# A change to a kernel

A Trainium2 kernel in raw Bass. Each change is traced through the code before it is run; then its result is given, and at the end why.

## The inputs

From the reference program:

~~~python
kernel_name = 'mk_prb_d1_jaxref_r4_9d34b8'
_drawn_inputs = setup_inputs
def setup_inputs(seed: int=0):
    np.random.seed(seed)
    _w = jnp.asarray
    def _L0_attn_setup():
        import jax, jax.numpy as jnp
        import numpy as np
        B, L, C, H, W = (4, 1024, 256, 16, 128)
        D = C // H
        STRIDE = W // 2
        def _local_attention(x, w_qkv, b_qkv, w_out, b_out):
            b, l, c = x.shape
            pad = -l % W
            x = jnp.pad(x, ((0, 0), (0, pad), (0, 0)))
            lp = l + pad
            qkv = (x @ w_qkv + b_qkv).reshape(b, lp, 3, H, D).transpose(2, 0, 3, 1, 4)
            q, k, v = (qkv[0], qkv[1], qkv[2])
            nw = (lp - W) // STRIDE + 1
            idx = jnp.arange(nw)[:, None] * STRIDE + jnp.arange(W)[None, :]
            qw = q[:, :, idx, :]
            kw = k[:, :, idx, :]
            vw = v[:, :, idx, :]
            scores = jnp.einsum('bhnqd,bhnkd->bhnqk', qw, kw) / jnp.sqrt(jnp.float32(D))
            probs = jax.nn.softmax(scores, axis=-1)
            ow = jnp.einsum('bhnqk,bhnkd->bhnqd', probs, vw)
            o = ow.transpose(0, 2, 3, 1, 4).reshape(b, nw * W, c)
            o = o @ w_out + b_out
            return o[:, :l, :]
        key = jax.random.key(seed)
        k0, k1, k2 = jax.random.split(key, 3)
        s = 0.02
        return {'x': jax.random.normal(k0, (B, L, C), jnp.float32), 'w_qkv': jax.random.normal(k1, (C, 3 * C), jnp.float32) * s, 'b_qkv': jnp.zeros((3 * C,), jnp.float32), 'w_out': jax.random.normal(k2, (C, C), jnp.float32) * s, 'b_out': jnp.zeros((C,), jnp.float32)}
    _L0_attn_in = _L0_attn_setup()
    def _L0_ffn_setup():
        import jax, jax.numpy as jnp
        import numpy as np
        TOP_K = 2
        key = jax.random.key(seed)
        k1, k2, k3, k4 = jax.random.split(key, 4)
        B, T, D, H, E = (2, 512, 256, 512, 8)
        x = jax.random.normal(k1, (B, T, D), dtype=jnp.float32)
        w12 = jax.random.normal(k2, (E, 2 * H, D), dtype=jnp.float32) * D ** (-0.5)
        w3 = jax.random.normal(k3, (E, D, H), dtype=jnp.float32) * H ** (-0.5)
        gate_w = jax.random.normal(k4, (E, D), dtype=jnp.float32) * D ** (-0.5)
        return {'x': x, 'w12': w12, 'w3': w3, 'gate_w': gate_w}
    _L0_ffn_in = _L0_ffn_setup()
    _d = {'L0_attn_x': _L0_attn_in['x'], 'L0_attn_w_qkv': _L0_attn_in['w_qkv'], 'L0_attn_b_qkv': _L0_attn_in['b_qkv'], 'L0_attn_w_out': _L0_attn_in['w_out'], 'L0_attn_b_out': _L0_attn_in['b_out'], 'L0_ffn_w12': _L0_ffn_in['w12'], 'L0_ffn_w3': _L0_ffn_in['w3'], 'L0_ffn_gate_w': _L0_ffn_in['gate_w']}
    _x0 = _d['L0_attn_x']
    _d['L0_attn_x'] = jax.random.normal(jax.random.fold_in(jax.random.key(seed), 1), (8, 512, 256), dtype=_x0.dtype)
    del _x0
    return _d
def setup_inputs(seed=0):
    import zlib
    import numpy as np
    out = dict(_drawn_inputs(seed))
    spreads = {'L0_attn_b_qkv': (0.0, 0.285), 'L0_attn_b_out': (0.0, 0.1)}
    factors = {'L0_attn_w_qkv': 7.014}
    for name, (base, spread) in spreads.items():
        noise = np.random.default_rng([zlib.crc32(name.encode()), seed]).standard_normal(out[name].shape)
        drawn = base * np.exp(spread * noise) if base else spread * noise
        out[name] = jnp.asarray(drawn.astype(out[name].dtype))
    for name, factor in factors.items():
        out[name] = (out[name] * factor).astype(out[name].dtype)
    return out
~~~

## The kernel

This version passes the check below. Parts that the changes do not touch are left out, as marked.

~~~python
from contextlib import ExitStack
import concourse.bass as bass
from concourse import mybir
F32 = mybir.dt.float32
BF16 = mybir.dt.bfloat16
F32R = mybir.dt.float32r
I32 = mybir.dt.int32
U32 = mybir.dt.uint32
ALU = mybir.AluOpType
ACT = mybir.ActivationFunctionType
AX_X = mybir.AxisListType.X
AX_XY = mybir.AxisListType.XY
P = 128
B, L, D = 8, 512, 256
NC_D = D // P
TB = L // P
NT = B * TB
H, HD = 16, 16
WIN, STRIDE = 128, 64
NWIN = L // WIN
SPAN = STRIDE * (NWIN - 1) + WIN
HH = H // 2
UNITS = 2 * NWIN
HQ = HH // 2
SCALE = float(HD) ** -0.5
E, FH = 8, 512
FC = FH // P
SLOT_TILES = (2 * B * L + E * (P - 1)) // P
XS_TILES = SLOT_TILES + 1
KT = 2 * NT
DUMP_ROW = 2 * B * L
EARLY = 4
FIRST_EXPERTS = 1
LATE = 6
PLACES_POOL = (0, 0, 8, 16)
PLACES_ACT = 24
PLACES_EACH = 4
# ... lines 38 to 48 stand in the diff
ROUND = 1.5 * 2.0 ** 23
GROUPS = ((0, 3), (3, 2), (5, 1))
NLEV = 6
# ... lines 52 to 58 stand in the diff
GROUP = 32
PLACES_A = 36
class Count:
    def __init__(self, start=0):
# ... lines 63 to 68 left out
def wait_some(eng, sem, value):
    if not (isinstance(value, int) and value == 0):
        eng.wait_ge(sem, value)
def layer(nc, x, wqkv, bqk, bv, wout, bout, gate, wexp, out):
    with ExitStack() as ctx:
        def sb(name, shape, dt=F32):
            return ctx.enter_context(nc.sbuf_tensor(name, shape, dt))
        def shared(name, shape, dt):
            with nc.sbuf_tensor(name, shape, dt) as buffer:
                return buffer
        def sem(name):
            return ctx.enter_context(nc.semaphore(name))
        xn_dram = nc.dram_tensor("xn_scratch", (B * L, D), F32, kind="Internal").ap()
        ys_dram = nc.dram_tensor("ys_scratch", (DUMP_ROW + SLOT_TILES * P, D), F32, kind="Internal").ap()
# ... lines 83 to 97 stand in the diff
        WOUT = sb("WOUT", [P, NC_D, D])
        BOUT = sb("BOUT", [P, D])
        IDF = sb("IDF", [P, P])
        GIDX, SIDX = sb("GIDX", [P, XS_TILES], U32)[:], sb("SIDX", [P, XS_TILES], U32)[:]
        IDB = IDF[:].bitcast(BF16).rearrange("p (n k) -> p n k", k=2)[:, :, 1]
        SIDE = sb("SIDE", [P, D])
        OTS = sb("OTS", [P, NC_D, P])
        SMALL = sb("SMALL", [P, 4 + HH])
        BQK, MNEG = SMALL[:, 0:4], SMALL[:, 4:4 + HH]
        MH = sb("MH", [P, 2, 2 * HH], BF16)
        UNIT = sb("UNIT", [P, 3 * HD])
        PW = sb("PW", [P, 2, NT])
        nq = 4 * SPAN // 2
        PARTS = WORK[:, 0:NPART * nq].bitcast(BF16).rearrange("p (l k t) -> p l k t", l=NPART, k=4)
        at = NPART * nq
        REST = WORK[:, at:at + SPAN]
        at += SPAN
        XNT = WORK[:, at:at + NC_D * SPAN].rearrange("p (c t) -> p c t", c=NC_D)
        at += NC_D * SPAN
        PT = WORK[:, at:at + 4 * BANK].rearrange("p (r n) -> p r n", r=4)
        assert at + 4 * BANK <= 4928
        at = 0
        def work(n):
            nonlocal at
# ... lines 122 to 130 stand in the diff
        YS = (SIDE[:], OTS[:].rearrange("p c n -> p (c n)"))
        at = 0
        def temp(n, dt=F32):
            nonlocal at
            at += n
            assert at <= E * WE
            v = WALL[:, at - n:at]
            return v if dt == F32 else v.bitcast(dt)
        at = EARLY * WE
# ... lines 140 to 151 left out
        NINT = 3 + NT + XS_TILES + P + KT + 1 + XS_TILES
        INTS = temp(E + NINT, I32)
        assert at <= LATE * WE
        at = LATE * WE
# ... lines 156 to 177 left out
        PLACE_A = flat[:, 22 * D:31 * D].bitcast(BF16).rearrange("p (s m) -> p s m", m=P)
        DENS = flat[:, 31 * D:32 * D]
        PLACES_HOME = temp((KT - PLACES_A) * P // 2)
        PLACE_B = PLACES_HOME.bitcast(BF16).rearrange("p (s m) -> p s m", m=P)
# ... lines 182 to 199 left out
        def bank(k, n=1):
            return PS[:, k * BANK:(k + n) * BANK]
# ... lines 202 to 245 left out
        st_full, probs_ready = sem("st_full"), sem("probs_ready")
# ... lines 247 to 256 left out
        weights_in = sem("weights_in")
        phase_done = sem("phase_done")
        y_stored = sem("y_stored")
        xs_in = [sem("xs_in0"), sem("xs_in1")]
        xt_full, xt_high, xt_free = sem("xt_full"), sem("xt_high"), sem("xt_free")
        rows_out = sem("rows_out")
        high_ready = [sem("high_ready0"), sem("high_ready1")]
# ... lines 264 to 270 stand in the diff
        rows_in = [sem(f"rows_in{b}") for b in range(EXTRA)]
        pool_step = sem("pool_step")
        out_done = sem("out_done")
# ... lines 274 to 279 left out
        HOT_MADE = 8
        def weights_of(eng, j, half):
            at = eng.value_load(EJ[0:1, bass.ds(j, 1)], min_val=0, max_val=E - 1) * WE
# ... lines 283 to 289 stand in the diff
        def _(sp):
            xv = x.rearrange("(t p) d -> p t d", p=P)
            for g in range(4):
                sp.dma_start(XN[:, 8 * g:8 * g + 8, :], xv[:, 8 * g:8 * g + 8, :]).then_inc(x_in[g], 16)
            nv = xn_dram.rearrange("(t p) d -> p t d", p=P)
            def store_xn(g):
                sp.wait_ge(xn_ready, 8 * g + 8)
                sp.dma_start(nv[:, 8 * g:8 * g + 8, :], XN[:, 8 * g:8 * g + 8, :]).then_inc(xn_out, 16)
            def store_xt(src):
                sp.wait_ge(tok_free, 2 * src + 2)
                sp.dma_start(xt_dram[src], XT[src][:, :, 0:SPAN]).then_inc(xt_out[src], 16)
            def outs(nb, half):
                for n in (2 * half, 2 * half + 1):
                    blk = BLOCKS[n]
                    sp.wait_ge(parts_ready, nb * 4 + n + 1)
                    to = pd_dram[nb, blk // 2, blk % 2].rearrange("l p t -> p l t")
                    if blk < 2:
                        for l, (row, rows) in enumerate(GROUPS):
                            sp.dma_start(to[:, row:row + rows, :],
                                         PARTS[:, l:l + 1, blk, :].to_broadcast([P, rows, SPAN])
                                         ).then_inc(parts_out[blk], 16)
                    else:
                        sp.dma_start(to[:, 0:NPART, :], PARTS[:, :, blk, :]).then_inc(parts_out[blk], 16)
            def backs(nb, par, half):
                for blk in BLOCKS[2 * half:2 * half + 2]:
                    of = pd_dram[nb, blk // 2, half].rearrange("l (d h) t -> (l d) (h t)", h=HH)
                    sp.wait_ge(parts_out[blk], PARTS_OUT[blk // 2] * (nb + 1))
                    stack = (QS, KS)[blk // 2][0:STK, par, half * HH:(half + 1) * HH]
                    if blk < 2:
                        sp.dma_start(stack, of).then_inc(stack_in[par][half], 16)
# ... lines 320 to 332 left out
            def load_tokens(b, first=False):
                if not first:
                    sp.wait_ge(w_full, b * 8)
                sp.dma_start(XNT, xt_dram[b + 1]).then_inc(xnt_in, 16)
            sp.wait_ge(xt_out[1], 16)
# ... lines 338 to 343 left out
            for src in range(2, B):
                sp.wait_ge(xt_out[src], 16)
            rv = rows_dram.rearrange("(t p) d -> p t d", p=P)
# ... lines 347 to 356 stand in the diff
                sp.dma_start(XR[:, t, :], xv[:, t, :]).then_inc(rest_in[b], 16)
                for k in range(2):
                    sp.dma_start(YG[:, t, k, :], yv[:, t, k, :]).then_inc(rest_in[b], 16)
            def rows_back(b):
                t = slice(b * TB, (b + 1) * TB)
                sp.dma_start(XN[:, t, :], rv[:, t, :]).then_inc(rows_in[b], 16)
                rest(b)
            def begin(b):
                if b:
                    sp.wait_ge(probs_ready, 2 * UNITS * b + 2)
# ... lines 367 to 369 left out
            def send(b):
                sp.wait_ge(r_free, b * NWIN + (NWIN + 1))
                t = slice(b * TB, (b + 1) * TB)
                sp.dma_start(ov[:, t, :], XN[:, t, :]).then_inc(out_done, 16)
            def keep(b):
                sp.wait_ge(r_free, (b + 1) * NWIN + 1)
                t = slice(b * TB, (b + 1) * TB)
                sp.dma_start(rv[:, t, :], XN[:, t, :]).then_inc(rows_out, 16)
            begin(0)
            load_experts(FIRST_EXPERTS, EARLY - 1)
            sp.wait_ge(early_done, 1)
            load_tokens(1)
            load_experts(EARLY - 1, LATE)
# ... lines 383 to 393 stand in the diff
                sp.dma_start(ov[:, t, :], XR[:, t, :]).then_inc(out_done, 16)
            for b in range(EXTRA, LAST):
                begin(b)
# ... lines 397 to 399 left out
                if b + 2 in LATER:
                    if LATER[b + 2] < EXTRA:
# ... lines 402 to 410 left out
            for n in range(NWIN):
                sp.wait_ge(r_free, LAST * NWIN + n + 2)
                t = LAST * TB + n
                sp.dma_start(ov[:, t, :], XN[:, t, :]).then_inc(out_done, 16)
            sp.wait_ge(out_done, 16 * (B - 1 + NWIN))
        @block.gpsimd
        def _(pool):
# ... lines 418 to 456 left out
            def link(ins):
                ins.then_inc(pool_step, 1)
                pool.wait_ge(pool_step, step.add())
# ... lines 460 to 463 left out
            def make_places(part):
                for i in range(PLACES_POOL[part], PLACES_POOL[part + 1]):
                    pool.tensor_scalar(out=place(i), in0=LANE, scalar1=IN_TILE[:, i:i + 1], scalar2=None,
                                       op0=ALU.is_equal, op1=ALU.bypass).then_inc(places_made, 1)
# ... lines 468 to 491 left out
            def find_slots():
# ... lines 493 to 501 left out
                link(pool.tensor_scalar(out=TILE, in0=TILE, scalar1=ROUND, scalar2=None, op0=ALU.add, op1=ALU.bypass))
                link(pool.tensor_scalar(out=TILE, in0=TILE, scalar1=-ROUND, scalar2=None, op0=ALU.add, op1=ALU.bypass))
                pool.sem_inc(tiles_ready, 1)
                link(pool.tensor_scalar(out=TMPS, in0=TILE, scalar1=-float(P), scalar2=None, op0=ALU.mult, op1=ALU.bypass))
                link(pool.tensor_tensor(out=IN_TILE, in0=slots, in1=TMPS, op=ALU.add))
                link(pool.tensor_scalar(out=LESS, in0=IN_TILE, scalar1=-1.0, scalar2=None, op0=ALU.mult, op1=ALU.bypass))
# ... lines 508 to 519 left out
            def gather(j):
                pool.indirect_dma_start(XS[:, j % 2, :], None, xn_dram,
                                        bass.IndirectOffsetOnAxis(GIDX[:, j:j + 1], 0)).then_inc(xs_in[j % 2], 16)
            def scatter(j):
# ... lines 524 to 529 stand in the diff
            gather(1)
            divide(6)
            divide(7)
            pool.wait_ge(xt_full, 1)
            gather(2)
            for j in range(SLOT_TILES):
                if j + 3 < XS_TILES:
                    pool.wait_ge(xt_full, j + 2)
                    gather(j + 3)
                pool.wait_ge(ys_ready, j + 2)
                scatter(j)
            for k in range(2):
                pool.wait_ge(y_out[k], 16 * ((SLOT_TILES + 1 - k) // 2))
            pool.sem_inc(y_stored, 1)
            for b in range(EXTRA, B):
# ... lines 545 to 558 left out
        def _(act):
# ... lines 560 to 567 left out
            act.sem_inc(probs_ready, 2)
            act.sem_inc(o_free, 1)
            act.sem_inc(ht_free, 1)
            def take_sqrt(g):
                act.wait_ge(var_ready, g + 1)
                act.activation(STD[:, 8 * g:8 * g + 8], VAR[:, 8 * g:8 * g + 8], ACT.Sqrt).then_inc(std_ready, 1)
            def take_part(blk, bk, full, n):
                wait_some(act, parts_out[blk], PARTS_OUT[blk // 2] * ((c["NB"].add() - 1) // 4))
                act.wait_ge(full, n)
# ... lines 577 to 583 stand in the diff
            def hot_rows(par, half):
                act.activation(KS[STK:DEEP, par, half * HH:(half + 1) * HH, :],
                               HOT.unsqueeze(2).to_broadcast([2 * HH, HH, SPAN]), ACT.Copy).then_inc(hot_made, 1)
            act.wait_ge(consts_made, HOT_MADE)
# ... lines 588 to 593 left out
            def take_values(n, bk, full, ready):
                act.wait_ge(full[0], full[1])
                act.activation(values_of(n), values_in(bk), ACT.Copy).then_inc(ready, 1)
            def take_gates(b):
                act.wait_ge(gates_full, b + 1)
                act.activation(GTS[:, b % 2, :], GT_BANK[:, b % 2, :], ACT.Copy).then_inc(gates_taken, 1)
            for i in range(NT // 2):
# ... lines 601 to 605 left out
                act.activation(XT[b][:, :, i % 2 * 2 * P:(i % 2 + 1) * 2 * P],
                               TOK_BANK[i % 2].rearrange("p (c n) -> p c n", c=NC_D), ACT.Copy).then_inc(tok_free, 1)
# ... lines 608 to 626 left out
            def exps(u, q):
                act.wait_ge(st_full, c["ST"].add())
                act.activation(PT[:, 2 * (u % 2) + q, :], ST_BANK[q], ACT.Exp, scale=SCALE).then_inc(probs_ready, 1)
            def sides():
# ... lines 631 to 633 left out
                act.activation(SIDE[:], O_SUMS, ACT.Copy).then_inc(sides_ready, 1)
                act.activation(DENS, O_COUNTS, ACT.Copy).then_inc(sides_ready, 1)
                act.wait_ge(sides_ready, 2 * n)
                act.sem_inc(o_free, 1)
            def scale(t, src, ready):
                act.wait_ge(rest_in[src], 48)
                for k in range(2):
                    act.activation(YG[:, t, k, :], YG[:, t, k, :], ACT.Copy, scale=PW[:, k, t:t + 1]).then_inc(ready, 1)
            def part_of_places(i):
# ... lines 643 to 648 left out
                at = lo if lo < PLACES_A else lo - PLACES_A
                of = (PLACE_A if lo < PLACES_A else PLACE_B)[:, at:at + PLACES_EACH, :]
                act.activation(of, of, ACT.Relu, bias=ONE8[:, 0:1], scale=-1.0).then_inc(act_places, 1)
            def batch(b):
                last = b == LAST
                for u in range(UNITS):
# ... lines 655 to 674 left out
                    if not (last and u == UNITS - 1):
                        exps((u + 1) % UNITS, 0)
                        exps((u + 1) % UNITS, 1)
                    if UNITS - 4 <= b * UNITS + u < UNITS + 2:
                        part_of_places(b * UNITS + u - UNITS + 4)
# ... lines 680 to 684 left out
            for stage in range(2):
                if stage == 0:
                    for b in range(EXTRA):
                        batch(b)
                    take_shift(EXTRA % 2, 1)
                else:
                    for b in range(EXTRA, B):
                        batch(b)
                    break
                def high_part(j, k, half, used=None):
                    weights = weights_of(act, j, half)
                    if used is not None:
                        act.wait_ge((h1_full, h2_full)[half], used)
                    act.activation(WS[:, 1 - k, half, 0], weights, ACT.Copy
                                   ).then_inc(high_ready[half], 1)
# ... lines 700 to 714 stand in the diff
                                   ACT.Copy).then_inc(xt_high, 1)
                def take_y(j, k, stored):
# ... lines 717 to 746 stand in the diff
        def _(dve):
            c = counts()
            step = Count()
            def link(ins):
                ins.then_inc(dve_step, 1)
                dve.wait_ge(dve_step, step.add())
            def tt(o, a, b, op):
                return dve.tensor_tensor(out=o, in0=a, in1=b, op=op)
            def ts(o, a, s1, s2, op0, op1):
                return dve.tensor_scalar(out=o, in0=a, scalar1=s1, scalar2=s2, op0=op0, op1=op1)
            def red(o, a, op, **kw):
                return dve.tensor_reduce(out=o, in_=a, axis=AX_X, op=op, **kw)
            def wide(v, n=E):
                return v.unsqueeze(2).to_broadcast([P, v.shape[1], n])
            for s in (r_free, w_free, ys_ready):
                dve.sem_inc(s, 1)
            dve.sem_inc(silu_ready, 2)
            dve.sem_inc(hid_done, 2)
            dve.sem_inc(xt_free, 2)
            def variance(g):
# ... lines 767 to 775 left out
                tt(tmp, ve, vo, ALU.add).then_inc(dve_step, 1)
                step.add()
                tt(mean, me, mo, ALU.add).then_inc(dve_step, 1)
                step.add()
                link(tt(dif, me, mo, ALU.subtract))
                ts(mean, mean, 0.5, None, ALU.mult, ALU.bypass).then_inc(dve_step, 1)
# ... lines 782 to 800 left out
            def split(n, first=False):
# ... lines 802 to 814 left out
                tt(PARTS[:, 2, blk, :], REST, PARTS[:, 1, blk, :], ALU.subtract).then_inc(parts_ready, 1)
            def route(half):
# ... lines 817 to 828 left out
                tt(MASK[:, ts_, :], oh1, oh2, ALU.add).then_inc(mask_ready, 1)
                tt(PA[:, ts_], M2[:, ts_], M1[:, ts_], ALU.subtract).then_inc(gap_ready, 1)
# ... lines 831 to 873 left out
            def take_max():
# ... lines 875 to 880 left out
                tt(MH[:, k, HH:2 * HH], MNEG, MH[:, k, 0:HH], ALU.subtract).then_inc(mh_ready, 1)
# ... lines 882 to 891 left out
            def invert_last():
                n = c["O"].add()
                dve.wait_ge(sides_ready, 2 * n)
                for k in range(NC_D):
                    of = DENS[:, k * P:(k + 1) * P]
                    dve.reciprocal(out=of, in_=of).then_inc(recip_ready, 1)
            def project(b, n):
# ... lines 899 to 903 left out
                tt(XN[:, t, :], R_BANK[:, 0:D], total, ALU.add).then_inc(r_free, 1)
            def tags(q):
# ... lines 906 to 909 left out
                tt(TAG[:, s, 0, :], hit, wide(KTI[:, s], XS_TILES), ALU.mult).then_inc(tags_made, 1)
                ts(TAG[:, s, 1, :], hit, LANE_OWN, None, ALU.mult, ALU.bypass).then_inc(tags_made, 1)
                if q:
                    dve.wait_ge(tags_made, 2 * q)
            def places():
                tt(PLACE_B[:, PLACES_FROM - PLACES_A:, :], LANE.unsqueeze(1).to_broadcast([P, KT - PLACES_FROM, P]),
                   wide(IN_TILE[:, PLACES_FROM:], P), ALU.is_equal).then_inc(places_made, KT - PLACES_FROM)
            def take_map():
# ... lines 918 to 922 left out
                link(ts(MB, hi, 0.0, float(P), ALU.is_gt, ALU.mult))
                link(tt(MA, MA, MB, ALU.subtract))
                link(ts(MB, hi, float(NT), float(B * L), ALU.is_gt, ALU.mult))
                link(tt(MB, MA, MB, ALU.subtract))
                link(dve.scalar_tensor_tensor(out=MAP[:, 1, :], in0=hi, scalar=0.0, in1=DUMP, op0=ALU.is_equal,
                                              op1=ALU.mult))
                link(tt(MA, MA, MAP[:, 1, :], ALU.add))
            def finish_map():
# ... lines 931 to 936 stand in the diff
                last = b == LAST
                pending = b and not ends(b - 1)
                for u in range(UNITS):
                    if not last and u < 4:
                        split(u)
                    if not (last and u >= UNITS - 3):
# ... lines 943 to 945 left out
                    if first == 0:
# ... lines 947 to 958 left out
                        if u == UNITS - 1:
# ... lines 960 to 974 left out
                    if last and u == UNITS - 1:
                        invert_last()
                    if u % 2 == 1 and u > 1:
                        project(b, u // 2 - 1)
                if not last:
                    c["W"].add(NWIN)
# ... lines 981 to 986 stand in the diff
                    for b in range(EXTRA):
                        batch(b, first=b)
                else:
# ... lines 990 to 1019 stand in the diff
        def _(pe):
            c = counts()
            def mm(o, a, b, start=True, stop=True):
                return pe.matmul(o, a, b, start=start, stop=stop)
            def project_block(o, blk, xt, full):
                for ch in range(NC_D):
                    last = mm(o, WQKV[:, ch, blk * P:(blk + 1) * P], xt[:, ch, 0:SPAN], ch == 0, ch == NC_D - 1)
                last.then_inc(full, 1)
            def project_values(o, n, xt, full):
                for ch in range(NC_D):
                    last = mm(o, xt[:, ch, n * STRIDE:n * STRIDE + WIN], WQKV[:, ch, 2 * D:3 * D],
                              ch == 0, ch == NC_D - 1)
                last.then_inc(full, 1)
            pe.wait_ge(consts_made, IDENTITY_MADE)
            def turn_pair(i):
# ... lines 1035 to 1037 left out
                for ch in range(NC_D):
                    for k in range(2):
                        last = pe.transpose(TOK_BANK[i % 2][:, (2 * ch + k) * P:(2 * ch + k + 1) * P],
                                            XN[:, 2 * i + k, ch * P:(ch + 1) * P], IDF[:])
# ... lines 1042 to 1051 left out
            def turn_gates(b):
                pe.wait_ge(gates_taken, b + 1)
                to = G_BANK.rearrange("p (b j e) -> p b j e", b=B, j=TB)[:, b]
                mm(to, GTS[:, b % 2, :], IDF[:].rearrange("p (j e) -> p j e", j=TB)[:, :, 0:E]).then_inc(scored, 1)
# ... lines 1056 to 1083 left out
            def ranks():
                pe.wait_ge(mask_ready, 2)
                mm(bank(7)[:, 0:NT * E], BEFORE, MASK.rearrange("p t e -> p (t e)"))
                mm(bank(7)[:, NT * E:2 * NT * E], ONES, MASK.rearrange("p t e -> p (t e)")).then_inc(ranks_full, 1)
# ... lines 1088 to 1102 left out
            def shifted(par, u):
# ... lines 1104 to 1106 left out
                for q in range(2):
                    pe.wait_ge(probs_ready, c["ST"].now() + 1)
# ... lines 1109 to 1114 left out
            def weighted(u):
# ... lines 1116 to 1118 left out
                pe.wait_ge(probs_ready, 2 * c["PV"].now() + 4)
                c["PV"].add()
                cols = slice(half * HD, half * HD + 2 * HD)
                for kind in range(2):
                    for h in range(HH):
                        group, chunk = h % HQ, h // HQ
                        at = kind * D + chunk * P
# ... lines 1126 to 1132 left out
            def project():
                pe.wait_ge(turned_ready, c["R"].now() + 1)
                pe.wait_ge(r_free, c["R"].now() + 1)
                for ch in range(NC_D):
                    if c["R"].now() == B * NWIN - 1 and ch:
                        pe.wait_ge(turned_ready, B * NWIN + ch)
# ... lines 1139 to 1151 left out
            def slot_map():
# ... lines 1153 to 1155 left out
                for q in range(8):
                    pe.wait_ge(tags_made, 2 * q + 2)
                    for s in range(q * PIECE, (q + 1) * PIECE):
                        last = mm(MAP_BANK, place(s), TAG[:, s, :, :].rearrange("p v j -> p (v j)"),
                                  s == 0, s == KT - 1)
                last.then_inc(map_full, 1)
            def batch(b, first=None):
                par, last, ends = b % 2, b == LAST, b in (EXTRA - 1, LAST)
                for u in range(UNITS):
# ... lines 1165 to 1171 left out
                    if u < UNITS - 3:
                        scores(par, u + 3)
                    elif not last:
                        k = u + 3 - UNITS
                        if k < 2:
                            pe.wait_ge(stack_in[1 - par][k], STACK_IN * ((b + 1) // 2 + 1))
                        scores(1 - par, k)
                    weighted(u)
# ... lines 1180 to 1185 stand in the diff
                    if first == 0 and u == 1:
                        ranks()
                    if first == 0 and u == 3:
                        pe.wait_ge(ranks_taken, 1)
# ... lines 1190 to 1193 left out
                    if u % 2 == 1 and (u > 1 or (b and b != EXTRA)):
# ... lines 1195 to 1197 left out
            for stage in range(2):
                if stage == 0:
                    for b in range(EXTRA):
                        batch(b, first=b)
                else:
                    for b in range(EXTRA, B):
# ... lines 1204 to 1210 left out
                pe.wait_ge(probs_ready, c["ST"].now() + 2)
                pe.wait_ge(weights_in, 16 * E * CHUNKS)
                pe.wait_ge(temps_done, 1)
                def tokens(j, k):
                    pe.wait_ge(xs_in[k], (j - k) * 8 + 16)
                    pe.wait_ge(xt_free, j + 1)
                    for ch in range(NC_D):
                        last = pe.transpose(bank(4 + k)[:, ch * P:(ch + 1) * P], XS[:, k, ch * P:(ch + 1) * P], IDF[:])
                    last.then_inc(xt_full, 1)
                def up(j, k, half):
# ... lines 1221 to 1227 stand in the diff
                        for lx, lw in ((0, 0), (0, 1), (1, 0)):
                            last = mm(bank(2 * k + half), XTS[:, k, lx, ch, :],
                                      WS[:, 1 - k, half, lw, ch, :], n == 0, n == 3 * NC_D - 1)
                            n += 1
                    last.then_inc(full, 1)
                def turn_hidden(j, k):
                    pe.wait_ge(hid_done, j + 3)
                    pe.wait_ge(ht_free, j + 1)
# ... lines 1236 to 1264 stand in the diff
                pe.wait_ge(y_full, SLOT_TILES)
                pe.sem_inc(phase_done, 1)
                pe.wait_ge(phase_done, 3)
_NAMES = ("L0_attn_x", "L0_attn_w_qkv", "L0_attn_b_qkv", "L0_attn_w_out", "L0_attn_b_out", "L0_ffn_w12", "L0_ffn_w3",
          "L0_ffn_gate_w")
def kernel(**inputs):
    import numpy as np
    import concourse.bacc as bacc
    from concourse.bass_utils import run_bass_kernel_spmd
    x, w_qkv, b_qkv, w_out, b_out, w12, w3, gate_w = (np.asarray(inputs[n]) for n in _NAMES)
    def down(w):
        return w.reshape(-1, P, w.shape[-1]).transpose(1, 0, 2).reshape(P, -1)
    def by_lane(w):
        return np.swapaxes(w.reshape(*w.shape[:-1], 4, HH, HD), -1, -2).reshape(w.shape)
    order, turn = (2, NC_D, HQ, HD, D), (1, 2, 0, 3, 4)
    w12_t = w12.transpose(0, 2, 1).reshape(E, NC_D, P, 2 * FH).transpose(2, 0, 1, 3).reshape(P, E, -1)
    w3_t = w3.transpose(0, 2, 1).reshape(E, FC, P, D).transpose(2, 0, 1, 3).reshape(P, E, -1)
    arrays = {
        "x": x.reshape(B * L, D),
        "wqkv": down(np.concatenate([by_lane(w_qkv[:, :2 * D]), w_qkv[:, 2 * D:]], axis=1)),
        "bqk": by_lane(b_qkv[:2 * D]).reshape(4, P).T,
        "bv": b_qkv[2 * D:].reshape(order[:-1]).transpose(turn[:-1]).reshape(NC_D, P).T,
        "wout": down(w_out.reshape(order).transpose(turn).reshape(D, D)),
        "bout": np.broadcast_to(b_out, (P, D)),
        "gate": down(gate_w.T),
# ... lines 1290 to 1296 stand in the diff
    layer(nc, *args)
    r = run_bass_kernel_spmd(nc, [arrays], core_ids=[0])
    return r.results[0]["out_0"].reshape(B, L, D)
~~~

## The check

Each version is built for the chip and then run in the instruction-level simulator with its race detector on. The run must end, and the outputs must be finite and agree with the reference within bounds. A version can fail by a data race, a semaphore race, a deadlock, NaN or inf, wrong values, a read of memory that it has not written, or a refusal by the build. The simulator fills memory that was never written with NaN and refuses most reads of bytes that still belong to an earlier tile.

## Change 1, to the kernel above

~~~diff
--- before.py
+++ after.py
@@ -38,11 +38,16 @@
 PLACES_FROM = PLACES_POOL[-1] + PLACES_ACT
 LAST = B - 1
 MAP_UNIT = 2
+EXACT_UP = 4
+LOW_EARLY = (3, 4)
+LOW_LATE = ((0, 1, 2), (5, 6))
+LOW_LAST = (7,)
 EXTRA = 2
 OWN = 3
 LATER = {4: 2, 5: 0, 6: 1}
 FIRST_LATER = min(LATER)
-WE = NC_D * 2 * FH + FC * D
+WU, WD = NC_D * 2 * FH, FC * D
+WE = WU + WD
 EPS = 1e-5
 BANK = 512
 FAR = -3.0e38
@@ -52,7 +57,7 @@
 STK = NLEV * HD
 DEEP = STK + 2 * HH
 BLOCKS = (0, 2, 1, 3)
-CHUNKS = 4
+CHUNKS = 2
 NPART = 3
 STACK_IN = (1 + len(GROUPS)) * 16
 PARTS_OUT = (len(GROUPS) * 16, 16)
@@ -83,15 +88,24 @@
         pd_dram = nc.dram_tensor("parts_scratch", (B, 2, 2, NLEV, P, SPAN), BF16, kind="Internal").ap()
         xt_dram = nc.dram_tensor("xt_scratch", (B, P, NC_D, SPAN), F32, kind="Internal").ap()
         rows_dram = nc.dram_tensor("rows_scratch", (EXTRA * L, D), F32, kind="Internal").ap()
+        def shared_behind(words, name, shape, dt):
+            with nc.sbuf_tensor(f"before_{name}", [P, words], F32):
+                return shared(name, shape, dt)
         WS = shared("WS", [P, 2, 2, 2, NC_D, FH], F32R)
         XN = sb("XN", [P, NT, D])
+        WALLR = shared("WALLR", [P, E * WE], F32R)
         WALL = sb("WALL", [P, E * WE])
+        stack = H * SPAN // 2
+        DOWN_RAW = shared_behind(stack, "DOWN_RAW", [P, E, FC * D], F32)
+        DOWN_LOW = shared_behind(stack, "DOWN_LOW", [P, E, FC * D], F32R)
         QALL = sb("QS", [P, 2, H, SPAN], BF16)
         QS = QALL[0:STK]
-        KS = sb("KS", [DEEP, 2, H, SPAN], BF16)
+        BETWEEN = sb("BETWEEN", [P, E * FC * D - 2 * stack])
+        KS = sb("KS", [DEEP, 2, H, SPAN], BF16)[:, ::-1]
         HOT = sb("HOT", [DEEP, HH], BF16)[STK:DEEP]
         EJ = sb("EJ", [1, XS_TILES], I32)[:]
         XTS = shared("XTS", [P, 2, 2, NC_D, P], F32R)
+        HTS = shared_behind(4 * D, "HTS", [P, 2, FC, P], F32R)
         WORK = sb("WORK", [P, 4928])
         VW = sb("VW", [P, NWIN, HH, 3 * HD])
         WQKV = sb("WQKV", [P, NC_D, 3 * D])
@@ -122,9 +136,9 @@
             at += n
             assert at <= 4928
             return WORK[:, at - n:at]
-        work(4 * D)
-        XS = work(2 * D).rearrange("p (b n) -> p b n", b=2)
-        HTS = work(FH).rearrange("p (c n) -> p c n", c=FC)
+        EXACT_XTS = work(4 * D).rearrange("p (k l c n) -> p k l c n", k=2, l=2, c=NC_D)[:, :, 0]
+        work(2 * FH)
+        XS = sb("XS", [P, 2, D])
         assert at <= NPART * nq + SPAN
         at = NPART * nq + 3 * SPAN + 2 * BANK
         HID = work(2 * FH).rearrange("p (b n) -> p b n", b=2)
@@ -264,7 +278,9 @@
         low_ready = [sem("low_ready0"), sem("low_ready1")]
         h1_full, silu_ready = sem("h1_full"), sem("silu_ready")
         h2_full, hid_done = sem("h2_full"), sem("hid_done")
-        ht_full, ht_free = sem("ht_full"), sem("ht_free")
+        ht_full, ht_high, ht_free = sem("ht_full"), sem("ht_high"), sem("ht_free")
+        down_in, raw_in = sem("down_in"), [sem(f"raw_in{e}") for e in range(E)]
+        low_made, hot_back = sem("low_made"), sem("hot_back")
         y_full, ys_ready = sem("y_full"), sem("ys_ready")
         y_out = [sem("y_out0"), sem("y_out1")]
         rest_in = [sem(f"rest_in{b}") for b in range(B)]
@@ -283,7 +299,7 @@
             return WALL[:, bass.ds(at, 2 * NC_D * FH)].rearrange("p (c h n) -> p c h n", c=NC_D, h=2)[:, :, half, :]
         def low_part(eng, j, k, half):
             weights = weights_of(eng, j, half)
-            eng.wait_ge(high_ready[half], j + 1)
+            eng.wait_ge(high_ready[half], j + 1 - EXACT_UP)
             eng.tensor_tensor(out=WS[:, 1 - k, half, 1], in0=weights, in1=WS[:, 1 - k, half, 0].bitcast(F32),
                               op=ALU.subtract).then_inc(low_ready[half], 1)
         @block.sync
@@ -347,10 +363,13 @@
             ov = out.rearrange("(t p) d -> p t d", p=P)
             def load_experts(first, last):
                 for e in range(first, last):
-                    n = WE // CHUNKS
+                    n = WU // CHUNKS
                     for c in range(CHUNKS):
                         w = slice(e * WE + c * n, e * WE + (c + 1) * n)
                         sp.dma_start(WALL[:, w], wexp[:, w]).then_inc(weights_in, 16)
+            def load_down(*experts):
+                for e in experts:
+                    sp.dma_start(DOWN_RAW[:, e], wexp[:, e * WE + WU:(e + 1) * WE]).then_inc(raw_in[e], 16)
             yv = ys_dram[0:DUMP_ROW].rearrange("(k t p) d -> p t k d", k=2, p=P)
             def rest(b):
                 t = slice(b * TB, (b + 1) * TB)
@@ -383,11 +402,17 @@
             begin(1)
             sp.wait_ge(map_done, 1)
             load_experts(LATE, E)
+            load_down(*LOW_EARLY)
             keep(0)
             load_tokens(2)
+            sp.wait_ge(probs_ready, 2 * UNITS * EXTRA + 2)
+            for some in LOW_LATE:
+                load_down(*some)
+            load_down(*LOW_LAST)
             keep(1)
             sp.wait_ge(rows_out, 16 * EXTRA)
             sp.wait_ge(y_stored, 1)
+            sp.dma_start(KS[STK:DEEP, 1], KS[STK:DEEP, 0]).then_inc(hot_back, 16)
             def send_later(n, b):
                 sp.wait_ge(later_ready, (n + 1) * TB)
                 t = slice(b * TB, (b + 1) * TB)
@@ -524,6 +549,9 @@
                 pool.indirect_dma_start(ys_dram, bass.IndirectOffsetOnAxis(SIDX[:, j:j + 1], 0),
                                         YS[j % 2], None).then_inc(y_out[j % 2], 16)
             pool.wait_ge(map_done, 1)
+            for e in range(E):
+                w = slice(e * WE + WU, (e + 1) * WE)
+                pool.dma_start(WALLR[:, w], wexp[:, w]).then_inc(down_in, 16)
             for blk in range(4):
                 pool.wait_ge(parts_out[blk], PARTS_OUT[blk // 2] * (EXTRA + 1))
             gather(0)
@@ -577,7 +605,7 @@
                 act.activation(PARTS[:, 0, blk, :], bk[:, 0:SPAN], ACT.Identity,
                                bias=BQK[:, blk:blk + 1]).then_inc(part0_ready, 1)
             def load_expert(e):
-                n = WE // CHUNKS
+                n = WU // CHUNKS
                 for c in range(CHUNKS):
                     w = slice(e * WE + c * n, e * WE + (c + 1) * n)
                     act.dma_start(WALL[:, w], wexp[:, w]).then_inc(weights_in, 16)
@@ -700,15 +728,18 @@
                 act.wait_ge(temps_done, 1)
                 act.wait_ge(weights_in, 16 * E * CHUNKS)
                 act.wait_ge(map_done, 1)
-                high_part(0, 0, 0)
-                high_part(0, 0, 1)
                 act.wait_ge(probs_ready, c["ST"].now() + 2)
                 def take_silu(j, k):
                     act.wait_ge(h1_full, j + 1)
                     act.activation(HID[:, k, :], bank(2 * k), ACT.Silu).then_inc(silu_ready, 1)
                 def take_ht(j):
                     act.wait_ge(ht_full, j + 1)
-                    act.activation(HTS, bank(6).rearrange("p (c n) -> p c n", c=FC), ACT.Copy).then_inc(ht_free, 1)
+                    act.activation(HTS[:, 0], bank(6).rearrange("p (c n) -> p c n", c=FC), ACT.Copy
+                                   ).then_inc(ht_high, 1)
+                def take_exact_xt(j, k):
+                    act.wait_ge(xt_full, j + 1)
+                    act.activation(EXACT_XTS[:, k], bank(4 + k)[:, 0:D].rearrange("p (c n) -> p c n", c=NC_D),
+                                   ACT.Copy).then_inc(xt_free, 1)
                 def take_xt(j, k):
                     act.wait_ge(xt_full, j + 1)
                     act.activation(XTS[:, k, 0], bank(4 + k)[:, 0:D].rearrange("p (c n) -> p c n", c=NC_D),
@@ -717,30 +748,41 @@
                     act.wait_ge(y_full, j + 1)
                     wait_some(act, y_out[k], 16 * stored)
                     act.activation(YS[k], bank(7)[:, 0:D], ACT.Copy).then_inc(ys_ready, 1)
-                take_xt(0, 0)
-                take_xt(1, 1)
-                act.wait_ge(rows_out, 16 * EXTRA)
-                high_part(1, 1, 0)
+                take_exact_xt(0, 0)
+                take_exact_xt(1, 1)
                 take_silu(0, 0)
-                high_part(1, 1, 1)
-                def tile(j, k, i):
-                    high_part(j + 2, k, 0, j + 1)
-                    take_silu(j + 1, 1 - k)
+                for j in range(EXACT_UP):
+                    k, split = j % 2, j + 2 >= EXACT_UP
+                    if j == 0:
+                        take_silu(1, 1)
                     take_ht(j)
-                    take_xt(j + 2, k)
-                    high_part(j + 2, k, 1, j + 1)
-                    take_y(j, k, i)
-                tile(0, 0, 0)
-                tile(1, 1, 0)
-                with act.Fori(1, SLOT_TILES // 2) as i:
+                    if j + 2 == EXACT_UP:
+                        act.wait_ge(rows_out, 16 * EXTRA)
+                    if split:
+                        high_part(j + 2, k, 0, j + 1)
+                    if j:
+                        take_silu(j + 1, 1 - k)
+                    if split:
+                        high_part(j + 2, k, 1, j + 1)
+                        take_xt(j + 2, k)
+                    else:
+                        take_exact_xt(j + 2, k)
+                    take_y(j, k, j // 2)
+                with act.Fori(EXACT_UP // 2, SLOT_TILES // 2) as i:
                     for k in range(2):
-                        tile(2 * i + k, k, i)
+                        j = 2 * i + k
+                        take_ht(j)
+                        high_part(j + 2, k, 0, j + 1)
+                        take_silu(j + 1, 1 - k)
+                        high_part(j + 2, k, 1, j + 1)
+                        take_xt(j + 2, k)
+                        take_y(j, k, i)
                 last = SLOT_TILES - 1
                 take_ht(last)
                 take_y(last, last % 2, last // 2)
                 act.wait_ge(ht_free, SLOT_TILES + 1)
                 act.wait_ge(ys_ready, SLOT_TILES + 1)
-                act.wait_ge(high_ready[1], XS_TILES)
+                act.wait_ge(high_ready[1], XS_TILES - EXACT_UP)
                 act.sem_inc(phase_done, 1)
                 act.wait_ge(phase_done, 3)
         @block.vector
@@ -931,6 +973,10 @@
                 link(dve.tensor_copy(GIDX, MB))
                 link(dve.tensor_copy(SIDX, MA))
                 dve.sem_inc(map_done, 1)
+            def down_low(e):
+                dve.wait_ge(raw_in[e], 16)
+                tt(DOWN_LOW[:, e], DOWN_RAW[:, e], WALLR[:, e * WE + WU:(e + 1) * WE].bitcast(F32), ALU.subtract
+                   ).then_inc(low_made, 1)
             def ends(b):
                 return b in (EXTRA - 1, LAST)
             def batch(b, first=None):
@@ -981,6 +1027,9 @@
                 if ends(b):
                     if not last:
                         invert()
+                        dve.wait_ge(down_in, 16 * E)
+                        for e in LOW_EARLY:
+                            down_low(e)
                     project(b, NWIN - 1)
             for stage in range(2):
                 if stage == 0:
@@ -990,30 +1039,47 @@
                     for b in range(EXTRA, B):
                         batch(b)
                     break
-                low_part(dve, 0, 0, 0)
                 dve.wait_ge(r_free, c["R"].now() + 1)
                 def hidden(j, k):
                     dve.wait_ge(silu_ready, j + 3)
                     dve.wait_ge(h2_full, j + 1)
                     tt(HID[:, k, :], HID[:, k, :], bank(2 * k + 1), ALU.mult).then_inc(hid_done, 1)
                 def low_xt(j, k):
-                    dve.wait_ge(xt_high, j + 1)
+                    dve.wait_ge(xt_high, j + 1 - EXACT_UP)
                     tt(XTS[:, k, 1], bank(4 + k)[:, 0:D].rearrange("p (c n) -> p c n", c=NC_D),
                        XTS[:, k, 0].bitcast(F32), ALU.subtract).then_inc(xt_free, 1)
-                low_xt(0, 0)
-                low_xt(1, 1)
-                low_part(dve, 0, 0, 1)
-                low_part(dve, 1, 1, 0)
-                hidden(0, 0)
-                low_part(dve, 1, 1, 1)
-                with dve.Fori(0, SLOT_TILES // 2) as i:
+                def low_ht(j):
+                    dve.wait_ge(ht_high, j + 1)
+                    tt(HTS[:, 1], bank(6).rearrange("p (c n) -> p c n", c=FC), HTS[:, 0].bitcast(F32),
+                       ALU.subtract).then_inc(ht_free, 1)
+                for n, some in enumerate(LOW_LATE):
+                    for e in some:
+                        down_low(e)
+                    if n == 0:
+                        hidden(0, 0)
+                low_ht(0)
+                for e in LOW_LAST:
+                    down_low(e)
+                for j in range(EXACT_UP):
+                    k = j % 2
+                    if j:
+                        low_ht(j)
+                    if j + 2 >= EXACT_UP:
+                        low_part(dve, j + 2, k, 0)
+                    hidden(j + 1, 1 - k)
+                    if j + 2 >= EXACT_UP:
+                        low_xt(j + 2, k)
+                        low_part(dve, j + 2, k, 1)
+                with dve.Fori(EXACT_UP // 2, SLOT_TILES // 2) as i:
                     for k in range(2):
                         j = 2 * i + k
+                        low_ht(j)
                         low_part(dve, j + 2, k, 0)
+                        hidden(j + 1, 1 - k)
                         low_xt(j + 2, k)
-                        hidden(j + 1, 1 - k)
                         low_part(dve, j + 2, k, 1)
-                dve.wait_ge(low_ready[1], XS_TILES)
+                low_ht(SLOT_TILES - 1)
+                dve.wait_ge(low_ready[1], XS_TILES - EXACT_UP)
                 dve.sem_inc(phase_done, 1)
                 dve.wait_ge(phase_done, 3)
         @block.tensor
@@ -1180,6 +1246,8 @@
                     if u < UNITS - 1:
                         shifted(par, u + 1)
                     elif not last:
+                        if b == EXTRA:
+                            pe.wait_ge(hot_back, 16)
                         shifted(1 - par, 0)
                     if not (last and u >= UNITS - 2):
                         shift_row()
@@ -1221,7 +1289,7 @@
                     full, free = ((h1_full, silu_ready), (h2_full, hid_done))[half]
                     if half == 0:
                         pe.wait_ge(xt_free, j + 3)
-                    pe.wait_ge(low_ready[half], j + 1)
+                    pe.wait_ge(low_ready[half], j + 1 - EXACT_UP)
                     pe.wait_ge(free, j + 1)
                     n = 0
                     for ch in range(NC_D):
@@ -1236,29 +1304,61 @@
                     for f in range(FC):
                         last = pe.transpose(bank(6)[:, f * P:(f + 1) * P], HID[:, k, f * P:(f + 1) * P], IDF[:])
                     last.then_inc(ht_full, 1)
-                def down(j, at):
+                def exact_up(j, k, half, e):
+                    full, free = ((h1_full, silu_ready), (h2_full, hid_done))[half]
+                    if half == 0:
+                        pe.wait_ge(xt_free, j + 3)
+                    pe.wait_ge(free, j + 1)
+                    for ch in range(NC_D):
+                        last = mm(bank(2 * k + half), EXACT_XTS[:, k, ch],
+                                  WALL[:, bass.ds(e * WE + (2 * ch + half) * FH, FH)], ch == 0, ch == NC_D - 1)
+                    last.then_inc(full, 1)
+                low = DOWN_LOW[:].rearrange("p e n -> p (e n)")
+                def down(j, e):
                     pe.wait_ge(ht_free, j + 2)
                     pe.wait_ge(ys_ready, j + 1)
+                    n = 0
                     for f in range(FC):
-                        last = mm(bank(7)[:, 0:D], HTS[:, f, :],
-                                  WALL[:, bass.ds(at + 2 * NC_D * FH + f * D, D)], f == 0, f == FC - 1)
+                        high = WALLR[:, bass.ds(e * WE + WU + f * D, D)]
+                        for part, of in ((0, high), (1, high), (0, low[:, bass.ds(e * WD + f * D, D)])):
+                            last = mm(bank(7)[:, 0:D], HTS[:, part, f, :], of, n == 0, n == 3 * FC - 1)
+                            n += 1
                     last.then_inc(y_full, 1)
                 def expert(j):
-                    return pe.value_load(EJ[0:1, bass.ds(j, 1)], min_val=0, max_val=E - 1) * WE
+                    return pe.value_load(EJ[0:1, bass.ds(j, 1)], min_val=0, max_val=E - 1)
                 tokens(0, 0)
                 tokens(1, 1)
-                up(0, 0, 0)
-                up(0, 0, 1)
+                e = expert(0)
+                exact_up(0, 0, 0, e)
+                exact_up(0, 0, 1, e)
                 pe.wait_ge(r_free, c["R"].now() + 1)
-                with pe.Fori(0, SLOT_TILES // 2) as i:
+                for j in range(EXACT_UP):
+                    k = j % 2
+                    if j:
+                        turn_hidden(j, k)
+                    if j + 1 < EXACT_UP:
+                        ahead = expert(j + 1)
+                        exact_up(j + 1, 1 - k, 0, ahead)
+                        if j == 0:
+                            turn_hidden(j, k)
+                        exact_up(j + 1, 1 - k, 1, ahead)
+                    else:
+                        up(j + 1, 1 - k, 0)
+                        up(j + 1, 1 - k, 1)
+                    tokens(j + 2, k)
+                    if j == 0:
+                        pe.wait_ge(down_in, 16 * E)
+                        pe.wait_ge(low_made, E)
+                    down(j, expert(j))
+                with pe.Fori(EXACT_UP // 2, SLOT_TILES // 2) as i:
                     for k in range(2):
                         j = 2 * i + k
+                        turn_hidden(j, k)
                         up(j + 1, 1 - k, 0)
-                        at = expert(j)
-                        turn_hidden(j, k)
+                        e = expert(j)
                         up(j + 1, 1 - k, 1)
                         tokens(j + 2, k)
-                        down(j, at)
+                        down(j, e)
                 j = SLOT_TILES - 1
                 turn_hidden(j, j % 2)
                 down(j, expert(j))
@@ -1290,7 +1390,7 @@
         "wexp": np.concatenate([w12_t, w3_t], axis=2).reshape(P, E * WE),
     }
     arrays = {f"in_{k}": np.ascontiguousarray(v) for k, v in arrays.items()}
-    nc = bacc.Bacc("TRN2", target_bir_lowering=False, num_devices=1)
+    nc = bacc.Bacc("TRN2", target_bir_lowering=False, num_devices=1, dynamic_dma_scratch_size=2048)
     args = [nc.dram_tensor(k, v.shape, mybir.dt.from_np(v.dtype), kind="ExternalInput").ap()
             for k, v in arrays.items()]
     args.append(nc.dram_tensor("out_0", (B * L, D), F32, kind="ExternalOutput").ap())
~~~

### Trace

1. The diff, in order.
 - Constants: `EXACT_UP = 4`, the `LOW_*` lists, WU = 2048, WD = 1024, WE = 3072, `CHUNKS` 4 to 2.
 - Buffers: WALLR over WALL; DOWN_RAW and DOWN_LOW over QS/BETWEEN/KS; KS reversed on its parity axis; HTS doubled inside WORK; XS on its own; EXACT_XTS over XTS.
 - Semaphores: `ht_high, down_in, raw_in, low_made, hot_back`.
 - SP: raw down weights, plus a copy restoring the hot rows. Pool: eight casting loads. ACT, DVE and PE: the expert phase reordered, with four exact tiles first and the down product in three terms. Builder: DMA scratch of 2048 bytes.

2. Is there space? BETWEEN is 8192 - 2*2560 = 3072 words, 12288 bytes. XS adds 512 words, 2048 bytes. The sum is 14336 bytes. Scratch falls from 16384 to 2048, also 14336. The temporary allocations end below the permanent ones that follow: DOWN_RAW ends at word 10752 of the 13312 held by QS, BETWEEN and KS. The net change is zero.

3. Which bytes does DOWN_RAW cover? Words 2560 to 10752 from the start of QS: QS parity 1 (2560..5120), BETWEEN (5120..8192), and KS's first physical half (8192..10752). `[:, ::-1]` makes that half logical parity 1. Experts 3 and 4 cover 5632..7680, wholly in BETWEEN, so `load_down(*LOW_EARLY)` meets no stack. Experts 0, 1, 2, 5, 6 and 7 touch parity 1.

4. Can the late loads overwrite batch 1's stacks during use? SP waits for `probs_ready` at 2*8*2+2 = 34. ACT starts it at 2 and each exp adds one, so 34 means 32 exps: every unit of batches 0 and 1, each exp behind `st_full`. Batch 2 is parity 0, as is `take_shift(EXTRA % 2, 1)`. Parity 1 is free.

5. Who restores KS rows 96..111 of parity 1? After `y_stored`, SP copies them from parity 0, where `hot_rows` writes the same HOT. PE waits for `hot_back` at b = 2, u = 7, before `shifted(1, 0)`, the first printed shifted call on parity 1 after the phase. The body of `scores` is left out; its stack rows are guarded by `stack_in`. DOWN_LOW's last PE reads precede `y_full`, then `ys_ready`, the scatter and `y_stored`, so the refill is ordered too.

6. Are the operands legal? WALLR is filled by `pool.dma_start` from F32 to F32R. The Trainium skill says that a float32r destination casts and that casts belong to GpSimd's queue; this load is there. SP's raw loads are F32 to F32. `down_low` takes SBUF operands; it writes over its own input at equal addresses and width. `low_ht` has one PSUM input. Matmul pairs are F32 with F32 in `exact_up`, F32R with F32R in `down`.

7. Could Pool's WALLR loads hit live temporaries? Pool waits for `map_done`, the gate SP uses for experts 6 and 7; experts 3..5 were already loaded after `early_done`. The edge between those two semaphores is in unseen lines, but SP passes early_done before its later map_done wait. Up sections still count 16*8*2 = 256 on `weights_in`, as both loaders and waiters use CHUNKS.

8. DVE at the end of batch 1 waits for `down_in` 128 and `raw_in[3]`, `raw_in[4]`. Pool issues its eight loads directly after map_done, before its parts wait and divides. SP issues experts 3 and 4 before `keep(0)`. Neither printed path needs the project call that follows, so no cycle appears.

9. WORK: EXACT_XTS takes 0..1024 and HTS 1024..2048, below the bound of 2240. They replace PARTS and some REST bytes. ACT's first write needs `xt_full`, hence a gather behind Pool's `parts_out` waits for all three sets. HID and YS are now written before `rows_out`. HID replaces PT, whose PE reads precede `h1_full`; SIDE and OTS are overwritten after `y_full`, and PE waits for r_free first.

10. First trips. PE tokens 0 and 1 need xt_free 1 and 2, the initial value. ACT raises it to 3 and 4; `exact_up(0)` needs 3. Silu 0 gives silu_ready 3, and DVE does experts 0, 1, 2 then hidden 0, giving hid_done 3. PE issues tile 1's first half before `turn_hidden(0)`, so ACT's silu 1 does not block `take_ht(0)`. Then ht_high 1, `low_ht(0)`, ht_free 2, expert 7, low_made 8. PE's wait for 8 comes just before `down(0)`, behind `turn_hidden(0)`. Closed.

11. Transition, j = 2: ACT takes ht 2, waits for rows_out 32 before touching WS over XN, makes high parts of tile 4 (`high_ready` 1), and takes xt 4 when xt_full is 5. PE reaches `tokens(4)` after both halves of exact tile 3, which need xt_free 6 and hid_done 4. DVE waits for high_ready 4+1-4 = 1 and xt_high 1. At j = 3 PE's `up(4)` needs xt_free 7 and low_ready 1; both come from DVE's j = 2 trip.

12. xt_free now has ACT and DVE as incrementers. Can a DVE count stand in for an ACT one? DVE's first later count needs xt_high, issued by ACT after its four exact counts, and ScalarE's queue is strict FIFO. Similarly ht_free's ACT seed precedes ht_high. Thresholds stay distinct.

13. Overwrites: `turn_hidden(j+1)` follows `down(j)` on PE and waits for ht_free j+2, so both HTS planes and bank 6 are free before they are refilled. Bank 6 is read by ACT, then by DVE after ht_high. `take_silu(j+1)` replaces HID read by `turn_hidden(j-1)`, earlier than up(j+1). WS reuse waits on h1_full and h2_full j+1.

14. Middle and end: at j = 4 PE turns 4, does up 5 with low_ready 2, loads tokens 6 and does down 4. At j = 69 it does up 70 and tokens 71 with xs_in[1] at 576 = 36*16. DVE adds `low_ht(70)`; ht_free ends at 1+71 = 72, the value ACT awaits. High and low counts end at 68 = 72-4. `value_load` reads EJ after tokens, behind map_done through the gather.

15. Weighing: no fault follows from the printed lines. The riskiest new access is the raw load over parity 1, closed by `probs_ready` 34 and, for the hot rows, `pe.wait_ge(hot_back, 16)`. Remaining doubt lies in the builder's handling of the reversed slice and the 2048-byte scratch, where the Trainium skill gives no rule for that size. A pass is forecast.

Verdict before the run: it passes the check (chance of passing: 77 in 100).

### Result

The version passed the check.

## Why change 1 passed

A near version read memory that it had not written, or went out of bounds:

~~~text
RuntimeError: Attempt to read data for sbuf tensor WALLR (id: 8) accessed memory that's potentially conflicting with
  - WALL (line 77, 
~~~

From that version to this one (the hunks that bear on the fault; 14 others are left out):

~~~diff
--- before.py
+++ after.py
@@ -39,11 +39,14 @@
 LAST = B - 1
 MAP_UNIT = 2
-EXACT_UP, EXACT_DOWN = 4, 6
-LOW_PARTS_AT = ((3, 4), (5, 6), (7, 0), (1,), (), (2,))
+EXACT_UP = 4
+LOW_EARLY = (3, 4)
+LOW_LATE = ((0, 1, 2), (5, 6))
+LOW_LAST = (7,)
 EXTRA = 2
 OWN = 3
 LATER = {4: 2, 5: 0, 6: 1}
 FIRST_LATER = min(LATER)
-WE = NC_D * 2 * FH + FC * D
+WU, WD = NC_D * 2 * FH, FC * D
+WE = WU + WD
 EPS = 1e-5
 BANK = 512
@@ -360,8 +364,11 @@
             def load_experts(first, last):
                 for e in range(first, last):
-                    n = WE // CHUNKS
+                    n = WU // CHUNKS
                     for c in range(CHUNKS):
                         w = slice(e * WE + c * n, e * WE + (c + 1) * n)
                         sp.dma_start(WALL[:, w], wexp[:, w]).then_inc(weights_in, 16)
+            def load_down(*experts):
+                for e in experts:
+                    sp.dma_start(DOWN_RAW[:, e], wexp[:, e * WE + WU:(e + 1) * WE]).then_inc(raw_in[e], 16)
             yv = ys_dram[0:DUMP_ROW].rearrange("(k t p) d -> p t k d", k=2, p=P)
             def rest(b):
@@ -538,4 +550,7 @@
                                         YS[j % 2], None).then_inc(y_out[j % 2], 16)
             pool.wait_ge(map_done, 1)
+            for e in range(E):
+                w = slice(e * WE + WU, (e + 1) * WE)
+                pool.dma_start(WALLR[:, w], wexp[:, w]).then_inc(down_in, 16)
             for blk in range(4):
                 pool.wait_ge(parts_out[blk], PARTS_OUT[blk // 2] * (EXTRA + 1))
@@ -591,5 +606,5 @@
                                bias=BQK[:, blk:blk + 1]).then_inc(part0_ready, 1)
             def load_expert(e):
-                n = WE // CHUNKS
+                n = WU // CHUNKS
                 for c in range(CHUNKS):
                     w = slice(e * WE + c * n, e * WE + (c + 1) * n)
@@ -963,4 +974,8 @@
                 link(dve.tensor_copy(SIDX, MA))
                 dve.sem_inc(map_done, 1)
+            def down_low(e):
+                dve.wait_ge(raw_in[e], 16)
+                tt(DOWN_LOW[:, e], DOWN_RAW[:, e], WALLR[:, e * WE + WU:(e + 1) * WE].bitcast(F32), ALU.subtract
+                   ).then_inc(low_made, 1)
             def ends(b):
                 return b in (EXTRA - 1, LAST)
@@ -1306,6 +1320,6 @@
                     n = 0
                     for f in range(FC):
-                        high = WALLR[:, bass.ds(e * WE + 2 * NC_D * FH + f * D, D)]
-                        for part, of in ((0, high), (1, high), (0, low[:, bass.ds(e * (FC * D) + f * D, D)])):
+                        high = WALLR[:, bass.ds(e * WE + WU + f * D, D)]
+                        for part, of in ((0, high), (1, high), (0, low[:, bass.ds(e * WD + f * D, D)])):
                             last = mm(bank(7)[:, 0:D], HTS[:, part, f, :], of, n == 0, n == 3 * FC - 1)
                             n += 1
@@ -1333,7 +1347,9 @@
                         up(j + 1, 1 - k, 1)
                     tokens(j + 2, k)
-                    exact_down(j, expert(j))
-                pe.wait_ge(cut_low, E)
-                with pe.Fori(EXACT_DOWN // 2, SLOT_TILES // 2) as i:
+                    if j == 0:
+                        pe.wait_ge(down_in, 16 * E)
+                        pe.wait_ge(low_made, E)
+                    down(j, expert(j))
+                with pe.Fori(EXACT_UP // 2, SLOT_TILES // 2) as i:
                     for k in range(2):
                         j = 2 * i + k
~~~

WALLR and WALL are two names for the same bytes. The easiest break is PE's `high = WALLR[:, bass.ds(e * WE + WU + f * D, D)]`, which needs down weights written as WALLR.

In the near version `load_experts` used `n = WE // CHUNKS` and stored whole experts, down part included, through `WALL[:, w]`. Its `down` read the down columns through WALLR; the lines that made its low parts, ahead of `pe.wait_ge(cut_low, E)`, are not printed. No printed line of that version writes WALLR. The simulator stopped at a read of WALLR that conflicts with WALL; the message is cut, so PE's matmul operand is the likely reader.

The passing version shrinks both loaders to `n = WU // CHUNKS`, leaving the down columns out of the WALL loads, and adds `pool.dma_start(WALLR[:, w], wexp[:, w])` over `e * WE + WU` to `(e + 1) * WE`. That load also casts, which the Trainium skill assigns to GpSimd's queue. `pe.wait_ge(down_in, 16 * E)` and DVE's matching wait put all eight loads, 128 counts, before the reads; `exact_up` and `weights_of` still read their columns as WALL.

The deciding rule, that the simulator refuses most reads of bytes under another name than the one that last wrote them, comes from the check's statement and the message. Whether the near version would harm a chip was not run.

The trace in hindsight. The forecast was right. Step 6 came nearest: it noted that `pool.dma_start` fills WALLR with a cast and paired the operand dtypes. Step 7 asked about live temporaries and recounted `weights_in` as 256. Neither tested whether every WALLR read follows a write under that name, the fault of the near version, so the real risk was closed only in part. Step 15 named the raw load over parity 1 as riskiest, which the near version's run does not bear on. The pass settles, for the build and simulator only, the doubts over the reversed slice and the 2048-byte scratch. Step 5's account of `scores` and step 7's edge between `early_done` and `map_done` rested on left-out lines.

To carry over. When a change lays a second tensor name over a buffer to read it in another dtype, check for each column read under the new name that a write under that same name, with a wait, comes first, and that nothing writes those columns under the old name between that write and the read.
